# A change to a kernel

A Trainium2 kernel in raw Bass. Each change is traced through the code before it is run; then its result is given, and at the end why.

## The kernel

This version passes the check below. Parts that the changes do not touch are left out, as marked.

~~~python
import math
import concourse.bass as bass
from concourse import mybir
from contextlib import ExitStack
FP32 = mybir.dt.float32
BF16 = mybir.dt.bfloat16
U32 = mybir.dt.uint32
ALU = mybir.AluOpType
ACT = mybir.ActivationFunctionType
AX = mybir.AxisListType
P = 128
D = 256
DC = D // P
# ... lines 14 to 17 left out
IC = INNER // P
STATE = 16
TAPS = 4
RANK = DK
LAYERS = 2
FFN = 704
FC = -(-FFN // P)
BLOCK = 16
EPS = 1e-5
STEP_BITS = 0x40800000
MAGIC = 1.5 * 2.0 ** 22
MAGIC_STEP = 0.75 * 2.0 ** 22
BANK = 512
def ge(eng, sem, value):
    if not (isinstance(value, int) and value <= 0):
        eng.wait_ge(sem, value)
# ... lines 34 to 39 left out
    def plus(self, k):
        return Tile(self.j + (self.u + k) // 2, (self.u + k) % 2)
class Steps:
    def __init__(self, eng, sem, base=0):
        self.eng, self.sem, self.base, self.n = eng, sem, base, 0
    def issued(self, ins):
        ins.then_inc(self.sem, 1)
        self.n += 1
    def wait(self):
        self.eng.wait_ge(self.sem, self.base + self.n)
    def __call__(self, ins):
        self.issued(ins)
        self.wait()
# ... lines 53 to 56 left out
    for step, src, out, tmp, amax, scale, inv, rows, width in jobs:
        step.issued(v.tensor_reduce(amax, blocks(src), axis=AX.X, op=ALU.max, apply_absolute_value=True))
    for step, src, out, tmp, amax, scale, inv, rows, width in jobs:
        step.wait()
        step.issued(v.tensor_scalar(scale, amax, 1.0 / 6.0, 1e-12, ALU.mult, ALU.max))
    for step, src, out, tmp, amax, scale, inv, rows, width in jobs:
        step.wait()
        step.issued(v.tensor_scalar(amax, scale, 1.0 + 2.0 ** -22, None, ALU.mult))
    for step, src, out, tmp, amax, scale, inv, rows, width in jobs:
        step.wait()
        step.issued(v.reciprocal(inv, amax))
    for step, src, out, tmp, amax, scale, inv, rows, width in jobs:
# ... lines 69 to 71 left out
    for step, src, out, tmp, amax, scale, inv, rows, width in jobs:
        step.wait()
        step.issued(v.tensor_scalar(tmp.bitcast(U32), out.bitcast(U32), 0x7F800000, None, ALU.bitwise_and))
    for step, src, out, tmp, amax, scale, inv, rows, width in jobs:
        step.wait()
        step.issued(v.tensor_scalar(tmp, tmp, 1.0, 1.5 * 2.0 ** 22, ALU.max, ALU.mult))
    for step, src, out, tmp, amax, scale, inv, rows, width in jobs:
        step.wait()
        step.issued(v.tensor_tensor(out, out, tmp, ALU.add))
    for step, src, out, tmp, amax, scale, inv, rows, width in jobs:
# ... lines 82 to 104 left out
def turn_weights(nc, name, ident, jobs):
    with ExitStack() as ctx:
        wide = max(src.shape[1] for src, _, _ in jobs)
        raw = ctx.enter_context(nc.sbuf_tensor(f"{name}_raw", [P, 2, wide], FP32))
        made = ctx.enter_context(nc.sbuf_tensor(f"{name}_made", [P, 2, wide], FP32))
        tmp = ctx.enter_context(nc.sbuf_tensor(f"{name}_tmp", [P, wide], FP32))
        amax = ctx.enter_context(nc.sbuf_tensor(f"{name}_amax", [P, wide // BLOCK], FP32))
        scale = ctx.enter_context(nc.sbuf_tensor(f"{name}_scale", [P, wide // BLOCK], FP32))
        inv = ctx.enter_context(nc.sbuf_tensor(f"{name}_inv", [P, wide // BLOCK], FP32))
        turned = ctx.enter_context(nc.psum_tensor(f"{name}_turned", [P, 2, 2 * BANK], FP32))
        loaded = [ctx.enter_context(nc.semaphore(f"{name}_loaded{i}")) for i in range(2)]
        chain = ctx.enter_context(nc.semaphore(f"{name}_chain"))
# ... lines 117 to 147 left out
        def _(pe):
            for k, (src, _, dests) in enumerate(jobs):
# ... lines 150 to 152 left out
                for c in range(len(dests)):
                    cw = min(P, w - c * P)
# ... lines 155 to 158 left out
        def _(act):
            for k, (src, _, dests) in enumerate(jobs):
                r, w = src.shape
                act.wait_ge(flipped, k + 1)
                for c, dest in enumerate(dests):
                    cw = min(P, w - c * P)
                    last = nc.scalar.activation(dest, turned[0:cw, k % 2, c * P:c * P + r], ACT.Copy)
                last.then_inc(kept, 1)
def modulation_phase(nc, name, cond, w_mod, ident, mods, columns):
    batches = cond.shape[0]
    W = w_mod.shape[1]
    sems = []
    with ExitStack() as ctx:
        def sb(n, shape, dt=FP32):
            return ctx.enter_context(nc.sbuf_tensor(f"{name}_{n}", shape, dt))
        def sem(n):
            sems.append(ctx.enter_context(nc.semaphore(f"{name}_{n}")))
            return sems[-1]
# ... lines 177 to 184 left out
        mod_ps = ctx.enter_context(nc.psum_tensor(f"{name}_mod_ps", [batches, W], FP32))
        s_c, s_w, s_act, s_cT, s_cTs = sem("c_loaded"), sem("w_loaded"), sem("silu"), sem("cT"), sem("cT_kept")
        s_mod, s_chain, s_row, s_store = sem("mod_done"), sem("chain"), sem("rows"), sem("stored")
# ... lines 188 to 231 left out
        def _(dve):
            dve.wait_ge(s_mod, 1)
            step = Steps(dve, s_chain)
            for a in range(2):
                shift, scale, gate = (mod_ps[:, (3 * a + k) * D:(3 * a + k + 1) * D] for k in range(3))
# ... lines 237 to 265 left out
def position_tables(nc, relT, relT_back, w_pk, w_pq, b_pk, b_pq, scale, split_dram,
                    key_ext, query_ext, key_edge, query_edge, head_mask, table_dram):
    sems = []
    with ExitStack() as ctx:
        def sb(n, shape, dt=FP32):
            return ctx.enter_context(nc.sbuf_tensor(f"pos_{n}", shape, dt))
        def sem(n):
            sems.append(ctx.enter_context(nc.semaphore(f"pos_{n}")))
            return sems[-1]
        rel = sb("rel", [P, 2, DC, EXT])
        w = sb("w", [P, 2, DC, D])
        bias = sb("bias", [P, 2, DC])
# ... lines 278 to 289 left out
        def _(sp):
            for k, (r, ww, b) in enumerate(((relT, w_pk, b_pk), (relT_back, w_pq, b_pq))):
                sp.dma_start(rel[:, k, :, :], r.rearrange("(c p) u -> p c u", p=P)).then_inc(s_in, 16)
                sp.dma_start(w[:, k, :, :], ww.rearrange("(c p) n -> p c n", p=P)).then_inc(s_in, 16)
                sp.dma_start(bias[:, k, :], b).then_inc(s_in, 16)
# ... lines 295 to 325 left out
        def _(act):
            ge(act, s_in, 16 * 6)
            nc.scalar.activation(bias[:, 1, :], bias[:, 1, :], ACT.Copy, scale=scale).then_inc(s_bias, 1)
            ge(act, s_bias, 1)
            for k in range(2):
                for f in range(DC):
                    ge(act, s_mm, k * DC + f + 1)
                    nc.scalar.activation(full[:, k, f, :], ps[:, k, f, :], ACT.Identity,
                                         bias=bias[:, k, f:f + 1], scale=scale if k else 1.0).then_inc(s_full, 1)
# ... lines 335 to 346 left out
        def _(dve):
            step = Steps(dve, s_chain)
            ge(dve, s_mask, 3)
            for k, edge, ends in ((0, key_edge, (0, EXT - 2)), (1, query_edge, (EXT - 2, 0))):
                for f in range(DC):
# ... lines 352 to 355 left out
                    for j, (to, width, first) in enumerate(DIFFERENCES[k]):
                        at = ends[j if k == 0 else 1 - j]
# ... lines 358 to 364 left out
def attention_stage(nc, x, columns, wqT, wkT, wvT, bq, bk, bv, scale, ident, key_edge, query_edge,
                    q_st, kl_st, kr_st, v_st, batches):
    T = x.shape[0] // batches
# ... lines 368 to 371 left out
    with ExitStack() as ctx:
        def sb(n, shape, dt=FP32):
            return ctx.enter_context(nc.sbuf_tensor(f"st_{n}", shape, dt))
        def pb(n, shape, dt=FP32):
            return ctx.enter_context(nc.psum_tensor(f"st_{n}", shape, dt))
        def sem(n):
            sems.append(ctx.enter_context(nc.semaphore(f"st_{n}")))
            return sems[-1]
        w = sb("w", [P, 3, DC, D])
        bias = sb("bias", [P, 2, DC])
# ... lines 382 to 395 left out
        edge = sb("edge", [2 * HEADS, 2, T])
# ... lines 397 to 408 left out
        s_e, s_edge, s_echain, s_eparts = sem("e"), sem("edge"), sem("echain"), sem("eparts")
# ... lines 410 to 415 left out
        def run(eng, batch):
            batch(Tile(0, 0), True, True, True)
            batch(Tile(0, 1), True, True, True)
            with eng.Fori(1, batches // 2 - 1) as j:
                batch(Tile(j, 0), False, True, True)
                batch(Tile(j, 1), False, True, True)
            batch(Tile(batches // 2 - 1, 0), False, True, False)
            batch(Tile(batches // 2 - 1, 1), False, False, False)
# ... lines 424 to 426 left out
        def _(sp):
            def load_x(t):
                ge(sp, s_xn, (t.n - 1) * TT)
                sp.dma_start(xt[:, t.u, :, :], x[bass.ds(t.n * T, T), :].rearrange("(t p) d -> p t d", p=P)).then_inc(s_x[t.u], 16)
            load_x(Tile(0, 0))
            for k, ww in enumerate((wqT, wkT, wvT)):
                sp.dma_start(w[:, k, :, :], ww.rearrange("(c p) n -> p c n", p=P)).then_inc(s_w, 16)
            for k, b in enumerate((bq, bk)):
                sp.dma_start(bias[:, k, :], b).then_inc(s_w, 16)
            sp.dma_start(bv_row[:, :], bv.unsqueeze(0).to_broadcast([P, D])).then_inc(s_w, 16)
            load_x(Tile(0, 1))
            ge(sp, s_ones, 2)
            for st, row, what in ((q_st, AT_ONE, 0), (kl_st, AT_Q0, 0), (kl_st, AT_Q1, 1),
                                  (kr_st, AT_Q0, 1), (kr_st, AT_Q1, 0)):
                for r in range(3):
                    for first in range(0, BH, P):
                        n = min(P, BH - first)
# ... lines 444 to 451 stand in the diff
                        for st in dests:
                            for j, s in enumerate(which):
                                row = j * DK + c * HALF_DK
# ... lines 455 to 463 left out
                    sp.dma_start(st[heads, AT_ONE:AT_ONE + 3, :],
                                 edge_parts[e * HEADS:(e + 1) * HEADS, u, 1, :, :]).then_inc(s_store[u], 16)
                ge(sp, s_vpad, 2)
# ... lines 467 to 472 stand in the diff
                ge(sp, s_x[u], 16 * batches // 2)
            ge(sp, s_const, 16 * 15 * -(-BH // P))
            for st in (q_st, kl_st, kr_st, v_st):
# ... lines 476 to 478 left out
        def _(pool):
# ... lines 480 to 489 left out
            def batch(t, first, more, load):
                if more:
                    scale_of(t.n + 1)
            run(pool, batch)
        @block.vector
        def _(dve):
            def norm_stats(t):
# ... lines 497 to 507 left out
                nc.vector.tensor_scalar(rstd[:, 0, :], mv[:, :, 1], EPS, None, ALU.add).then_inc(s_ve, 1)
                ge(dve, s_hT, b * TT)
                nc.vector.tensor_scalar(col[:, :, :].unsqueeze(3), columns[:, :, :, bass.ds(b, 1)], 1.0, None,
                                        ALU.mult).then_inc(s_col, 1)
            def normalize(t):
# ... lines 513 to 515 left out
                for i in range(TT):
                    nc.vector.tensor_scalar(xn[:, i, :], xt[:, t.u, i, :], mv[:, i, 0:1], rstd[:, 1, i:i + 1],
                                            ALU.subtract, ALU.mult).then_inc(s_xn, 1)
# ... lines 519 to 522 left out
            def batch(t, first, more, load):
# ... lines 524 to 550 left out
                for i in range(TT):
                    dve.wait_ge(s_v, b * TT + i + 1)
                    nc.vector.tensor_tensor(v_out[:, u, :, i, 0:DK], v_ps[:, i % 2, 0:D].rearrange("p (h d) -> p h d", d=DK),
                                            bv_row[:, :].rearrange("p (h d) -> p h d", d=DK),
                                            ALU.add).then_inc(s_vout, 1)
# ... lines 556 to 603 left out
        def _(act):
# ... lines 605 to 616 left out
            nc.scalar.activation(bias[:, 0, :], bias[:, 0, :], ACT.Copy, scale=scale).then_inc(s_bias, 1)
            ge(act, s_bias, 1)
            def batch(t, first, more, load):
                b = t.n
                for side in range(2):
                    for f in range(DC):
                        for g in range(NH):
# ... lines 624 to 627 left out
                            nc.scalar.activation(full[:, side, f, g * BANK:(g + 1) * BANK], qk_ps[:, k % 2, :],
                                                 ACT.Identity, bias=bias[:, side, f:f + 1],
                                                 scale=1.0 if side else scale).then_inc(s_full, 1)
                for side in range(2):
                    for g in range(NH):
# ... lines 633 to 635 left out
                        nc.scalar.activation(edge[:, side, g * BANK:(g + 1) * BANK], e_ps[0:2 * HEADS, (side * NH + g) % 2, :],
                                             ACT.Copy).then_inc(s_edge, 1)
# ... lines 638 to 640 left out
def attention_loop(nc, ident, key_ext, query_ext, q_st, kl_st, kr_st, v_st, table_dram, ctx_dram, heads, T):
# ... lines 642 to 646 left out
    PARTS = tuple((t, t + 2) for t in range(0, TT, 2))
# ... lines 648 to 653 left out
    with ExitStack() as ctx:
        def sb(n, shape, dt=FP32):
            return ctx.enter_context(nc.sbuf_tensor(f"at_{n}", shape, dt))
        def pb(n, shape, dt=FP32):
            return ctx.enter_context(nc.psum_tensor(f"at_{n}", shape, dt))
        def sem(n):
            sems.append(ctx.enter_context(nc.semaphore(f"at_{n}")))
            return sems[-1]
# ... lines 662 to 693 left out
        def _(sp):
# ... lines 695 to 701 left out
            def store_tables(n1, u1, t):
                ge(sp, s_tab, n1 * NE + 2 * t + 2)
                part = [t < z for _, z in PARTS].index(True)
# ... lines 705 to 865 left out
        def _(act):
            def keep_table(n1, e):
                act.wait_ge(s_E, n1 * NE + e + 1)
                part = [e < 2 * z for _, z in PARTS].index(True)
                ge(act, s_tw[part], n1 * (16 * (PARTS[part][1] - PARTS[part][0])))
                nc.scalar.activation(tab[:, e, :], e_ps[:, 0:BAND], ACT.Copy).then_inc(s_tab, 1)
            def exps(m1, i):
                ge(act, s_max, m1 + 1)
                ge(act, s_T, m1 * 2 - 2)
                nc.scalar.activation(probs[:, i % 2, :], s_ps[:, i % 2, :], ACT.Exp, bias=nmax[:, i % 2:i % 2 + 1],
                                     scale=1.0).then_inc(s_exp, 1)
# ... lines 877 to 907 left out
        def _(dve):
            def maxima(m1, i, u):
# ... lines 910 to 914 left out
                nc.vector.tensor_tensor(near, near, skew[:, u, 0, i, c0:c0 + (hi - lo) * P], ALU.add).then_inc(s_add, 1)
                ge(dve, s_add, m1 + 1)
                nc.vector.tensor_reduce(nmax[:, b:b + 1], s_ps[:, b, :], axis=AX.X, op=ALU.max, negate=True).then_inc(s_max, 1)
# ... lines 918 to 924 left out
            def normalise(group, n0, u0, more=1):
# ... lines 926 to 929 left out
                nc.vector.reciprocal(share[:, :], summed[:, :, DK]).then_inc(s_share, 1)
                ge(dve, s_share, done + 1)
                o = out[:, u0, group * GROUP * DK:(group + 1) * GROUP * DK].rearrange("p (t d) -> p t d", d=DK)
                nc.vector.tensor_tensor(o, summed[:, :, 0:DK], share[:, :].unsqueeze(2).to_broadcast([P, GROUP, DK]),
                                        ALU.mult).then_inc(s_out, 1)
            lanes = ident[:, :].rearrange("p (a d) -> p d a", d=VW)
            nc.vector.tensor_reduce(pick[:, :], lanes, axis=AX.X, op=ALU.add).then_inc(s_pick, 1)
# ... lines 937 to 955 left out
def attention_output(nc, x_in, x_out, mods, ctx_dram, woT, bo, ident, batches):
    T = x_in.shape[0] // batches
    TT = T // P
    sems = []
    with ExitStack() as ctx:
        def sb(n, shape, dt=FP32):
            return ctx.enter_context(nc.sbuf_tensor(f"ao_{n}", shape, dt))
        def sem(n):
            sems.append(ctx.enter_context(nc.semaphore(f"ao_{n}")))
            return sems[-1]
# ... lines 966 to 981 left out
        def _(sp):
            sp.dma_start(w[:, :, :], woT.rearrange("(c p) n -> p c n", p=P)).then_inc(s_w, 16)
            sp.dma_start(bo_row[:, :], bo.unsqueeze(0).to_broadcast([P, D])).then_inc(s_w, 16)
            for b in range(batches):
                sp.dma_start(gate[:, b, :], mods[b, 2:3, :].to_broadcast([P, D])).then_inc(s_w, 16)
# ... lines 987 to 1004 left out
        def _(dve):
            ge(dve, s_w, 16 * (2 + batches))
            def batch(b):
# ... lines 1008 to 1013 left out
                for t in range(TT):
                    ge(dve, s_o, b * TT + t + 1)
                    nc.vector.tensor_tensor(res[:, t % 2, :], o_ps[:, t % 2, 0:D], bo_row[:, :], ALU.add).then_inc(s_b, 1)
                    ge(dve, s_b, b * TT + t + 1)
                    nc.vector.tensor_tensor(res[:, t % 2, :], res[:, t % 2, :],
                                            gate[:, bass.ds(b, 1), :].rearrange("p a d -> p (a d)"), ALU.mult).then_inc(s_g, 1)
                    ge(dve, s_g, b * TT + t + 1)
                    nc.vector.tensor_tensor(yt[:, t, :], res[:, t % 2, :], xt[:, t, :], ALU.add).then_inc(s_y, 1)
# ... lines 1022 to 1050 left out
        def _(act):
            def batch(b):
                for t in range(TT):
                    ge(act, s_T, b * TT + t + 1)
                    ge(act, s_o, b * TT + max(0, t - 1))
                    nc.scalar.activation(tokT[:, t % 2, :, :], t_ps[:, t % 2, 0:D].rearrange("p (c q) -> p c q", q=P),
                                         ACT.Copy).then_inc(s_tokT, 1)
# ... lines 1058 to 1061 left out
def attention_phase(nc, x_in, x_out, mods, columns, a, ident, batches):
    T = x_in.shape[0] // batches
    TT = T // P
    BH = batches * HEADS
    scale = 1.0 / math.sqrt(DK * 3)
# ... lines 1067 to 1073 left out
    with ExitStack() as ctx:
        def sb(n, shape, dt=FP32):
            return ctx.enter_context(nc.sbuf_tensor(f"att_{n}", shape, dt))
# ... lines 1077 to 1081 left out
        position_tables(nc, a["relT"], a["relT_back"], a["WpkT"], a["WpqT"], a["bpk"], a["bpq"], scale, split,
                        key_ext, query_ext, key_edge, query_edge, head_mask, tables)
        attention_stage(nc, x_in, columns, a["WqT"], a["WkT"], a["WvT"], a["bq"], a["bk"], a["bv"], scale, ident,
                        key_edge, query_edge, q_st, kl_st, kr_st, v_st, batches)
        attention_loop(nc, ident, key_ext, query_ext, q_st, kl_st, kr_st, v_st, tables, ctx_dram, BH, T)
    attention_output(nc, x_in, x_out, mods, ctx_dram, a["WoT"], a["bo"], ident, batches)
def ffn_phase(nc, name, x_in, x_out, mods, w_gate, w_up, w_down, ident, batches):
# ... lines 1089 to 1091 left out
    HALF = FFN // 2
    sems = []
    with ExitStack() as ctx:
        def sb(n, shape, dt=FP32):
            return ctx.enter_context(nc.sbuf_tensor(f"{name}_{n}", shape, dt))
        def pb(n, shape, dt=FP32):
            return ctx.enter_context(nc.psum_tensor(f"{name}_{n}", shape, dt))
        def sem(n):
            sems.append(ctx.enter_context(nc.semaphore(f"{name}_{n}")))
            return sems[-1]
# ... lines 1102 to 1116 stand in the diff
        stats = sb("stats", [P, 6])
        mean_var = sb("mean_var", [P, 2])
        rstd = sb("rstd", [P, 2])
# ... lines 1120 to 1122 left out
        magic = sb("magic", [P, 1])
        xn = sb("xn", [P, 2, D])
        xq = sb("xq", [P, 2, D])
        xtmp, htmp = sb("xtmp", [P, D]), sb("htmp", [P, FFN])
        xamax, hamax = sb("xamax", [P, 2, D // BLOCK]), sb("hamax", [P, 2, FFN // BLOCK])
        xstride, hstride = sb("xstride", [P, D // BLOCK]), sb("hstride", [P, FFN // BLOCK])
        xscale, hscale = sb("xscale", [P, D // BLOCK]), sb("hscale", [P, FFN // BLOCK])
        xinv, hinv = sb("xinv", [P, D // BLOCK]), sb("hinv", [P, FFN // BLOCK])
        xqT = sb("xqT", [P, 2, DC, P])
        gate = sb("gate", [P, 2, FFN])
        h = sb("h", [P, FFN])
        hq = sb("hq", [P, 2, FFN])
        hqT = sb("hqT", [P, 2, FC, P])
        res = sb("res", [P, 2, D])
        gu_ps = pb("gu_ps", [P, 4, BANK])
# ... lines 1138 to 1143 stand in the diff
        s_stats, s_mv, s_vareps = sem("stats"), sem("mean_var_done"), sem("vareps")
        s_rstd, s_centered, s_scaled, s_xn = sem("rstd_done"), sem("centered"), sem("scaled"), sem("xn_done")
        s_xchain, s_hchain, s_xq, s_xT, s_xqT = sem("xchain"), sem("hchain"), sem("xq_done"), sem("xT_done"), sem("xqT_done")
        s_gate, s_gu, s_silu, s_h, s_hq = sem("gate_done"), sem("gate_up_done"), sem("silu_done"), sem("h_done"), sem("hq_done")
        s_hT, s_hqT, s_out = sem("hT_done"), sem("hqT_done"), sem("out_done")
        s_gated, s_res = sem("gated"), sem("res_done")
        s_xscale, s_hscale = sem("xscale_done"), sem("hscale_done")
# ... lines 1151 to 1156 stand in the diff
        yt = x_out.rearrange("(n p) d -> n p d", p=P)
# ... lines 1158 to 1165 stand in the diff
                    body(Tile(j, u), *stages(4))
            for n in range(tiles - 4, tiles + 2):
                body(Tile(n // 2, n % 2), *stages(n))
        def mod_row(tile, kind):
            return mod[:, bass.ds(tile.j // pairs_per_batch, 1), kind, :].rearrange("p a d -> p (a d)")
        ctx.callback(clear_semaphores, nc, sems)
# ... lines 1172 to 1179 stand in the diff
            def load_xr(t):
                ge(sp, s_res, t.n - 1)
                sp.dma_start(xr[:, t.u, :], xt[t.n]).then_inc(s_xr[t.u], 16)
            def store(t):
                sp.wait_ge(s_res, t.n + 1)
                sp.dma_start(yt[t.n], res[:, t.u, :]).then_inc(s_store[t.u], 16)
# ... lines 1186 to 1191 stand in the diff
                load_xr(t.plus(1))
                if more:
                    load_x(t.plus(6))
# ... lines 1195 to 1206 left out
                sp.wait_ge(s_store[u], 16 * (tiles // 2))
        @block.gpsimd
        def _(pool):
# ... lines 1210 to 1217 stand in the diff
                    ge(pool, s_xq, t2.n)
                    pool.wait_ge(s_xchain, t2.n * QSTEPS + 1)
                if ahead:
                    k, u = t3.n, t3.u
                    pool.wait_ge(s_centered, k + 1)
                    pool.tensor_tensor(xn[:, u, :], xn[:, u, :], mod_row(t3, 0), ALU.mult).then_inc(s_scaled, 1)
                if norm:
                    pool.tensor_scalar(xscale[:, :], xamax[:, t2.u, :], 1.0 / 6.0, 1e-12, ALU.mult, ALU.max).then_inc(s_xscale, 1)
                if ahead:
                    k, u = t3.n, t3.u
                    pool.wait_ge(s_scaled, k + 1)
                    pool.tensor_tensor(xn[:, u, :], xn[:, u, :], mod_row(t3, 1), ALU.add).then_inc(s_xn, 1)
# ... lines 1230 to 1232 left out
                if last:
# ... lines 1234 to 1236 left out
                    pool.tensor_tensor(res[:, u, :], res[:, u, :], xr[:, u, :], ALU.add).then_inc(s_res, 1)
                if middle:
                    pool.tensor_scalar(hscale[:, :], hamax[:, t.u, :], 1.0 / 6.0, 1e-12, ALU.mult, ALU.max).then_inc(s_hscale, 1)
                if early:
# ... lines 1241 to 1243 left out
                    pool.tensor_tensor(rstd[:, 0:1], mean_var[:, 1:2], eps[:, :], ALU.add).then_inc(s_vareps, 1)
                    pool.tensor_scalar(shift[:, :], mean_var[:, 0:1], -1.0, None, ALU.mult)
# ... lines 1246 to 1248 left out
                    pool.tensor_tensor(shift[:, :], shift[:, :], rstd[:, 1:2], ALU.mult).then_inc(s_shift, 1)
# ... lines 1250 to 1254 left out
                if middle:
                    k, u = t.n, t.u
# ... lines 1257 to 1267 stand in the diff
                t4, t2, t0 = t.plus(4), t.plus(2), t.plus(-2)
                if norm:
                    k, u = t2.n, t2.u
                    xs, xd = xn[:, u, :], xq[:, u, :]
                    xstep = Steps(dve, s_xchain, k * QSTEPS)
                    dve.wait_ge(s_xn, k + 1)
                    ge(dve, s_xq, k - 1)
                    xstep.issued(v.tensor_reduce(xamax[:, u, :], blocks(xs), axis=AX.X, op=ALU.max, apply_absolute_value=True))
                if middle:
                    k, u = t.n, t.u
                    hd = hq[:, u, :]
                    hstep = Steps(dve, s_hchain, k * QSTEPS)
                    dve.wait_ge(s_gu, k + 1)
                    dve.wait_ge(s_silu, k + 1)
                    v.tensor_tensor(h[:, :].rearrange("p (a w) -> p a w", a=2),
                                    gate[:, u, :].rearrange("p (a w) -> p a w", a=2),
                                    gu_ps[:, 2:4, 0:HALF], ALU.mult).then_inc(s_h, 1)
                if norm:
                    xstep.wait()
                    xstep.issued(v.tensor_scalar(xstride[:, :], xamax[:, t2.u, :], TIGHT / 6.0, TIGHT * 1e-12, ALU.mult, ALU.max))
                if middle:
                    dve.wait_ge(s_h, t.n + 1)
                    ge(dve, s_hq, t.n - 1)
                    hstep.issued(v.tensor_reduce(hamax[:, t.u, :], blocks(h[:, :]), axis=AX.X, op=ALU.max, apply_absolute_value=True))
# ... lines 1292 to 1313 left out
                if middle:
                    hstep.wait()
                    ge(dve, s_hT, t.n - 1)
                    hstep.issued(v.tensor_tensor(blocks(hd), blocks(h[:, :]),
                                                 hinv[:, :].unsqueeze(2).to_broadcast([P, FFN // BLOCK, BLOCK]), ALU.mult))
# ... lines 1319 to 1323 left out
                if middle:
                    hstep.wait()
                    hstep.issued(v.tensor_scalar(htmp[:, :].bitcast(U32), hd.bitcast(U32), STEP_BITS, None, ALU.bitwise_and))
                if last:
# ... lines 1328 to 1330 left out
                    v.tensor_tensor(res[:, u, :], out_ps[:, 0:D], mod_row(t0, 2), ALU.mult).then_inc(s_gated, 1)
                if norm:
                    dve.wait_ge(s_xstep, t2.n + 1)
                    xstep.issued(v.tensor_tensor(xd, xd, xtmp[:, :], ALU.add))
                    xstep.wait()
                    xstep.issued(v.tensor_tensor(xd, xd, xtmp[:, :], ALU.subtract))
                if middle:
                    dve.wait_ge(s_hstep, t.n + 1)
# ... lines 1339 to 1347 stand in the diff
                    k, u = t0.n, t0.u
                    pe.wait_ge(s_hqT, k + 1)
                    ge(pe, s_gated, k)
                    for c in range(FC):
                        cw = min(P, FFN - c * P)
                        mm = nc.tensor.matmul(out_ps[:, 0:D], hqT[0:cw, u, c, :], wd[0:cw, c, :],
                                              start=(c == 0), stop=(c == FC - 1))
                    mm.then_inc(s_out, 1)
                if turn:
# ... lines 1357 to 1360 left out
                    for c in range(DC):
                        mm = nc.tensor.transpose(xT_ps[:, c * P:(c + 1) * P], xq[:, u, c * P:(c + 1) * P],
                                                 ident[:, :])
                    mm.then_inc(s_xT, 1)
                if hturn:
# ... lines 1366 to 1369 left out
                    for c in range(FC):
                        cw = min(P, FFN - c * P)
                        mm = nc.tensor.transpose(hT_ps[0:cw, c * P:(c + 1) * P], hq[:, u, c * P:c * P + cw],
                                                 ident[:, :])
                    mm.then_inc(s_hT, 1)
                if turn:
# ... lines 1376 to 1379 left out
                    for w, at in ((wg, 0), (wu, 2)):
                        for a in range(2):
                            for c in range(DC):
                                mm = nc.tensor.matmul(gu_ps[:, at + a, 0:HALF], xqT[:, u, c, :],
# ... lines 1384 to 1393 stand in the diff
                    k, u = t1.n, t1.u
                    act.wait_ge(s_xT, k + 1)
                    ge(act, s_gu, k - 1)
                    nc.scalar.activation(xqT[:, u, :, :], xT_ps[:, 0:D].rearrange("p (c t) -> p c t", t=P), ACT.Copy).then_inc(s_xqT, 1)
                if ahead:
# ... lines 1399 to 1402 left out
                    nc.scalar.activation(xn[:, u, :], x[:, u, :], ACT.Identity, bias=shift[:, :],
                                         scale=rstd[:, 1:2]).then_inc(s_centered, 1)
                if norm:
                    act.wait_ge(s_xchain, t.plus(2).n * QSTEPS + AT_MASK)
                    nc.scalar.activation(xtmp[:, :], xtmp[:, :], ACT.Identity, bias=magic[:, :],
                                         scale=MAGIC_STEP).then_inc(s_xstep, 1)
                if hturn:
# ... lines 1410 to 1413 left out
                    whole = (FC - 1) * P
                    nc.scalar.activation(hqT[:, u, 0:FC - 1, :], hT_ps[:, 0:whole].rearrange("p (c t) -> p c t", t=P), ACT.Copy)
                    cw = FFN - whole
                    nc.scalar.activation(hqT[0:cw, u, FC - 1, :], hT_ps[0:cw, whole:whole + P],
                                         ACT.Copy).then_inc(s_hqT, 1)
                if middle:
                    act.wait_ge(s_hchain, t.n * QSTEPS + AT_MASK)
                    nc.scalar.activation(htmp[:, :], htmp[:, :], ACT.Identity, bias=magic[:, :],
                                         scale=MAGIC_STEP).then_inc(s_hstep, 1)
                if turn:
                    t1 = t.plus(1)
                    k, u = t1.n, t1.u
                    act.wait_ge(s_gate, k + 1)
# ... lines 1427 to 1433 stand in the diff
AT_CONV, AT_CONV_ACT = (7, 22, 28, 34), (16, 31, 37, 43)
AT_OUT, AT_OUT_ACT = (11, 13, 16, 18), (17, 19, 22, 24)
AT_DTK, AT_DTK_ACT = (52, 2, 15, 32), (56, 8, 21, 38)
# ... lines 1437 to 1448 left out
TIMES_C_POOL = tuple(s for s in range(IC * STATE) if s * 18 // (IC * STATE) != (s + 1) * 18 // (IC * STATE))
POOL_LAG = 3
def slots_before(s, pool):
    return sum((i in TIMES_C_POOL) == pool for i in range(s))
# ... lines 1453 to 1458 left out
    def plus(self, k):
        t = super().plus(k)
        return Item(t.j, t.u, None if self.n_static is None else self.n_static + k)
def first_body(k):
    return k.n_static == -1
def mamba_weights(nc, name, w, layer, ident, wx, diag, skip, wz, xpT, dtT, outT, cols, a_neg):
    sems = []
    with ExitStack() as ctx:
        taps = ctx.enter_context(nc.sbuf_tensor(f"{name}_taps", [P, IC, TAPS], FP32))
        a_exp = ctx.enter_context(nc.sbuf_tensor(f"{name}_a_exp", [P, IC, STATE], FP32))
        for n in ("loaded", "exp_done", "weights_made"):
            sems.append(ctx.enter_context(nc.semaphore(f"{name}_{n}")))
        loaded, exp_done, made = sems
# ... lines 1472 to 1490 left out
        def _(dve):
# ... lines 1492 to 1497 left out
            nc.vector.tensor_scalar(a_neg[:, :, :], a_exp[:, :, :], -1.0, None, ALU.mult).then_inc(made, 1)
            dve.wait_ge(made, 1)
def mamba_layer(nc, name, layer, x_src, x_base, x_dst, mods, w, ident, batches):
    T = x_src.shape[0] // batches
    assert T == 2 * BANK
    items = 2 * batches
    QT = BANK // P
    first, last = layer == 0, layer == LAYERS - 1
    bc_dram = nc.dram_tensor(f"{name}_bc_rows", (2, 2 * STATE, BANK), FP32, kind="Internal").ap()
    with ExitStack() as ctx:
        def sb(n, shape, dt=FP32):
            return ctx.enter_context(nc.sbuf_tensor(f"{name}_{n}", shape, dt))
        def pb(n, shape, dt=FP32):
            return ctx.enter_context(nc.psum_tensor(f"{name}_{n}", shape, dt))
        sems = []
        def sem(n):
            sems.append(ctx.enter_context(nc.semaphore(f"{name}_{n}")))
            return sems[-1]
# ... lines 1516 to 1526 left out
        mod = sb("mod", [P, nrow, D])
        ln = sb("ln", [P, 2, D])
        src = sb("src", [P, QT, D])
# ... lines 1530 to 1542 left out
        edge = sb("edge", [P, IC, TAPS - 1])
# ... lines 1544 to 1564 left out
        s_const, s_set, s_mod = sem("const_loaded"), sem("const_set"), sem("mod_loaded")
# ... lines 1566 to 1585 left out
        RING = [("T", 0, 1), ("T", 1, 1), ("dt", 1, 0), ("xc", 0, 1), ("xc", 1, 1), ("conv", 0, 1), ("out", 0, -1),
# ... lines 1587 to 1591 left out
        def ring_bank(kind, i, k, rel):
            at = RING.index((kind, i, rel))
            return (at + len(RING) * k.u) % 2
        def ring_free(pe, kind, i, k, rel, head, scan, tail):
            here = {1: head, 0: scan, -1: tail}
            at = RING.index((kind, i, rel)) - 2
# ... lines 1598 to 1617 left out
        def run(eng, body):
            body(Item(-1, 0, -2), True, False, False, False)
            body(Item(-1, 1, -1), True, True, False, False)
            body(Item(0, 0, 0), True, True, True, False)
            if items > 2:
                body(Item(0, 1, 1), True, True, True, True)
                body(Item(1, 0, 2), True, True, True, True)
            if items > 4:
                with eng.Fori(1, items // 2 - 1) as j:
                    body(Item(j, 1), True, True, True, True)
                    body(Item(j + 1, 0), True, True, True, True)
            body(Item(items // 2 - 1, 1, items - 1), False, False, True, True)
            body(Item(items // 2, 0, items), False, False, False, True)
# ... lines 1631 to 1633 left out
        def _(sp):
# ... lines 1635 to 1646 left out
            def body(k, ahead, head, scan, tail):
# ... lines 1648 to 1680 left out
        def _(pool):
# ... lines 1682 to 1688 left out
            def norm_scale(t, side, done):
                at = t.n * 2
# ... lines 1691 to 1696 left out
            def body(k, ahead, head, scan, tail):
# ... lines 1698 to 1748 left out
        def _(dve):
# ... lines 1750 to 1779 left out
            def body(k, ahead, head, scan, tail):
# ... lines 1781 to 1847 left out
        def _(pe):
            def body(k, ahead, head, scan, tail):
# ... lines 1850 to 1930 left out
        def _(act):
            nc.scalar.preload_act_table_set(EXP_LN)
            act.wait_ge(s_set, 6)
            def body(k, ahead, head, scan, tail):
# ... lines 1935 to 1951 left out
                def center(x, side, half):
                    for i in range(half * rows, half * rows + rows):
                        ins = nc.scalar.activation(x[:, i, :], x[:, i, :], ACT.Identity, bias=shift[:, side, i:i + 1],
                                                   scale=rstd[:, side, 1, i:i + 1])
                    return ins
                for s in range(SLOTS):
                    c, n = divmod(s, STATE)
                    if scan:
# ... lines 1960 to 1962 left out
                        nc.scalar.activation(dA[:, s % DA_RING, :], dt[:, c, :], ACT.Exp,
                                             scale=a_neg[:, c, n:n + 1]).then_inc(s_dA, 1)
# ... lines 1965 to 2042 left out
    mods = [dram(f"mods{i}", (batches, 2, 3, D)) for i in range(2)]
    x1, x2, x_mid, x3 = (dram(n, (tokens, D)) for n in ("x1", "x2", "x_mid", "x3"))
    with ExitStack() as ctx:
        ident = ctx.enter_context(nc.sbuf_tensor("ident", [P, P], FP32))
# ... lines 2047 to 2060 left out
    batches, T, _ = arr["L0_attn_x"].shape
# ... lines 2062 to 2079 left out
    for n, src in (("inT", "in_proj_w"), ("xpT", "x_proj_w"), ("dtT", "dt_proj_w"),
                   ("outT", "out_proj_w")):
# ... lines 2082 to 2091 left out
~~~

## The check

Each version is built for the chip and then run in the instruction-level simulator with its race detector on. The run must end, and the outputs must be finite and agree with the reference within bounds. A version can fail by a data race, a semaphore race, a deadlock, NaN or inf, wrong values, a read of memory that it has not written, or a refusal by the build. The simulator fills memory that was never written with NaN and refuses most reads of bytes that still belong to an earlier tile.

## Change 1, to the kernel above

~~~diff
--- before.py
+++ after.py
@@ -444,8 +444,6 @@
                         sp.dma_start(st[first:first + n, row + r, :], ones[0:n, what, :]).then_inc(s_const, 16)
             def batch(t, first, more, load):
                 b, u = t.n, t.u
-                if load:
-                    load_x(t.plus(2))
                 for side, (which, dests) in enumerate(((SPLIT_Q, (q_st,)), (SPLIT_K, (kl_st, kr_st)))):
                     for c in range(DC):
                         sp.wait_ge(s_parts, b * NPROJ + side * DC * NH + (c + 1) * NH)
@@ -467,6 +465,8 @@
                 sp.wait_ge(s_vout, (b + 1) * TT)
                 sp.dma_start(v_st[heads, :, :].rearrange("h p n -> p h n"),
                              v_out[:, u, :, :, :].rearrange("p h t d -> p h (t d)")).then_inc(s_store[u], 16)
+                if load:
+                    load_x(t.plus(2))
             run(sp, batch)
             for u in range(2):
                 ge(sp, s_store[u], ROUND * batches // 2)
@@ -1102,15 +1102,23 @@
         wg = sb("wg", [P, DC, FFN])
         wu = sb("wu", [P, DC, FFN])
         wd = sb("wd", [P, FC, D])
-        jobs = []
-        for w, t in ((w_gate, wg), (w_up, wu)):
-            for r in range(0, FFN, P):
-                n = min(P, FFN - r)
-                jobs.append((w[r:r + n, :], "fp4", [t[:, c, r:r + n] for c in range(DC)]))
-        for r in range(0, D, P):
-            jobs.append((w_down[r:r + P, :], "fp4",
-                         [wd[0:min(P, FFN - c * P), c, r:r + P] for c in range(FC)]))
-        turn_weights(nc, f"{name}_w", ident, jobs)
+        edge = FFN // P * P
+        tail = FFN - edge
+        widths = (FFN, FFN, edge // P * D, edge // P * D, D)
+        starts = tuple(sum(widths[:k]) for k in range(len(widths)))
+        jobs = len(widths)
+        raw = sb("w_raw", [P, sum(widths)])
+        made = sb("w_made", [P, sum(widths)])
+        wtmp = sb("w_tmp", [P, sum(widths)])
+        wamax, wstride, winv, wscale = (sb(n, [P, sum(widths) // BLOCK]) for n in ("w_amax", "w_stride", "w_inv", "w_scale"))
+        def part(a, k):
+            return a[:, starts[k]:starts[k] + widths[k]]
+        def blocks_of(a):
+            return a.rearrange("p (n k) -> p n k", k=BLOCK)
+        def part_blocks(a, k):
+            return a[:, starts[k] // BLOCK:(starts[k] + widths[k]) // BLOCK]
+        def spread(a, k):
+            return part_blocks(a, k).unsqueeze(2).to_broadcast([P, widths[k] // BLOCK, BLOCK])
         mod = sb("mod", [P, batches, 3, D])
         x = sb("x", [P, 2, D])
         xr = sb("xr", [P, 2, D])
@@ -1138,6 +1146,8 @@
         xT_ps = pb("xT_ps", [P, BANK])
         hT_ps = pb("hT_ps", [P, 2 * BANK])
         out_ps = pb("out_ps", [P, BANK])
+        turned_up = gu_ps[:, :, :].rearrange("p (c a) w -> p c (a w)", c=DC)
+        turned_down = gu_ps[:, 0:2, :].rearrange("p a w -> p (a w)")
         s_mod, s_half = sem("mod_loaded"), sem("half_set")
         s_x = [sem(f"x_loaded{i}") for i in range(2)]
         s_xr = [sem(f"xr_loaded{i}") for i in range(2)]
@@ -1151,6 +1161,10 @@
         s_shift, s_magic = sem("shift_done"), sem("magic_set")
         s_xstep, s_hstep = sem("xstep_done"), sem("hstep_done")
         s_store = [sem(f"stored{i}") for i in range(2)]
+        s_raw = [sem(f"weights_loaded{k}") for k in range(jobs)]
+        s_wfront, s_wstep, s_wback, s_wscale = sem("wfront"), sem("wstep"), sem("wback"), sem("wscale")
+        s_wq, s_wT, s_wkept = sem("wq"), sem("wT"), sem("w_kept")
+        FRONT, BACK = 5, 2
         QSTEPS, AT_MASK = 7, 5
         TIGHT = 1.0 + 2.0 ** -22
         xt = x_in.rearrange("(n p) d -> n p d", p=P)
@@ -1158,8 +1172,12 @@
         pairs_per_batch = per_batch // 2
         def stages(n):
             return [0 <= n + ahead < tiles for ahead in (4, 3, 2, 1, 0, -1, -2)]
-        def run(eng, body):
+        def run(eng, body, prepare):
+            for k in range(2):
+                prepare(k)
             for n in range(-4, 4):
+                if n + 6 <= jobs:
+                    prepare(n + 6)
                 body(Tile(n // 2, n % 2), *stages(n))
             with eng.Fori(2, tiles // 2 - 2) as j:
                 for u in range(2):
@@ -1172,8 +1190,8 @@
         block = ctx.enter_context(nc.Block())
         @block.sync
         def _(sp):
-            sp.dma_start(mod[:, :, :, :].rearrange("p b k d -> p b (k d)"), mods.rearrange("b k d -> b (k d)")
-                         .unsqueeze(0).to_broadcast([P, batches, 3 * D])).then_inc(s_mod, 16)
+            for k in range(2):
+                sp.dma_start(part(raw, k), w_down[k * P:(k + 1) * P, :]).then_inc(s_raw[k], 16)
             def load_x(t):
                 ge(sp, s_centered, t.n - 1)
                 sp.dma_start(x[:, t.u, :], xt[t.n]).then_inc(s_x[t.u], 16)
@@ -1186,6 +1204,13 @@
             load_x(Tile(0, 0))
             load_x(Tile(0, 1))
             load_xr(Tile(0, 0))
+            for k, w in ((2, w_gate), (3, w_up)):
+                sp.dma_start(part(raw, k).rearrange("p (i d) -> p i d", d=D),
+                             w[0:edge, :].rearrange("(i p) d -> p i d", p=P)).then_inc(s_raw[k], 16)
+            for at, w in ((0, w_gate), (tail, w_up)):
+                sp.dma_start(part(raw, 4)[at:at + tail, :], w[edge:FFN, :]).then_inc(s_raw[4], 16)
+            sp.dma_start(mod[:, :, :, :].rearrange("p b k d -> p b (k d)"), mods.rearrange("b k d -> b (k d)")
+                         .unsqueeze(0).to_broadcast([P, batches, 3 * D])).then_inc(s_mod, 16)
             for t in range(2, 6):
                 load_x(Tile(t // 2, t % 2))
             def turn(t, more):
@@ -1210,8 +1235,19 @@
             pool.memset(magic[:, :], MAGIC).then_inc(s_magic, 1)
             pool.memset(half[:, :], -0.5).then_inc(s_half, 1)
             pool.memset(eps[:, :], EPS).then_inc(s_half, 1)
-            pool.wait_ge(s_mod, 16)
             pool.wait_ge(s_half, 2)
+            def prepare(k):
+                if k < jobs:
+                    pool.wait_ge(s_wfront, FRONT * k + 1)
+                    pool.tensor_scalar(part_blocks(wscale, k), part_blocks(wamax, k), 1.0 / 6.0, 1e-12,
+                                       ALU.mult, ALU.max).then_inc(s_wscale, 1)
+                if k > 0:
+                    pool.wait_ge(s_wscale, k)
+                    pool.wait_ge(s_wback, BACK * k)
+                    out = blocks_of(part(made, k - 1))
+                    pool.tensor_tensor(out, out, spread(wscale, k - 1), ALU.mult).then_inc(s_wq, 1)
+                if k == 3:
+                    pool.wait_ge(s_mod, 16)
             def body(t, early, ahead, norm, turn, middle, hturn, last):
                 t4, t3, t2, t0 = t.plus(4), t.plus(3), t.plus(2), t.plus(-2)
                 if norm:
@@ -1257,11 +1293,29 @@
                     pool.wait_ge(s_hscale, k + 1)
                     pool.wait_ge(s_hchain, (k + 1) * QSTEPS)
                     fp4_scale(pool, hq[:, u, :], hscale[:, :], P, FFN).then_inc(s_hq, 1)
-            run(pool, body)
+            run(pool, body, prepare)
         @block.vector
         def _(dve):
-            dve.wait_ge(s_mod, 16)
             v = nc.vector
+            def prepare(k):
+                if k < jobs:
+                    front = Steps(dve, s_wfront, FRONT * k)
+                    src, out = part(raw, k), part(made, k)
+                    dve.wait_ge(s_raw[k], 32 if k == 4 else 16)
+                    front(v.tensor_reduce(part_blocks(wamax, k), blocks_of(src), axis=AX.X, op=ALU.max, apply_absolute_value=True))
+                    front(v.tensor_scalar(part_blocks(wstride, k), part_blocks(wamax, k), TIGHT / 6.0, TIGHT * 1e-12,
+                                          ALU.mult, ALU.max))
+                    front(v.reciprocal(part_blocks(winv, k), part_blocks(wstride, k)))
+                    front(v.tensor_tensor(blocks_of(out), blocks_of(src), spread(winv, k), ALU.mult))
+                    front.issued(v.tensor_scalar(part(wtmp, k).bitcast(U32), out.bitcast(U32), STEP_BITS, None, ALU.bitwise_and))
+                if k > 0:
+                    back = Steps(dve, s_wback, BACK * (k - 1))
+                    out, tmp = part(made, k - 1), part(wtmp, k - 1)
+                    dve.wait_ge(s_wstep, k)
+                    back(v.tensor_tensor(out, out, tmp, ALU.add))
+                    back.issued(v.tensor_tensor(out, out, tmp, ALU.subtract))
+                if k == jobs:
+                    dve.wait_ge(s_mod, 16)
             def blocks(a):
                 return a.rearrange("p (n k) -> p n k", k=BLOCK)
             def body(t, early, ahead, norm, turn, middle, hturn, last):
@@ -1339,9 +1393,31 @@
                     hstep.issued(v.tensor_tensor(hd, hd, htmp[:, :], ALU.add))
                     hstep.wait()
                     hstep.issued(v.tensor_tensor(hd, hd, htmp[:, :], ALU.subtract))
-            run(dve, body)
+            run(dve, body, prepare)
         @block.tensor
         def _(pe):
+            def prepare(k):
+                if k == 0:
+                    return
+                m = k - 1
+                w = part(made, m)
+                pe.wait_ge(s_wq, m + 1)
+                ge(pe, s_wkept, m)
+                if m < 2:
+                    for c in range(FC):
+                        cw = min(P, FFN - c * P)
+                        mm = nc.tensor.transpose(turned_down[0:cw, c * P:(c + 1) * P], w[:, c * P:c * P + cw], ident[:, :])
+                elif m < 4:
+                    for i in range(edge // P):
+                        for c in range(DC):
+                            mm = nc.tensor.transpose(turned_up[:, c, i * P:(i + 1) * P],
+                                                     w[:, i * D + c * P:i * D + (c + 1) * P], ident[:, :])
+                else:
+                    for c in range(DC):
+                        mm = nc.tensor.transpose(turned_up[:, c, 0:P], w[:, c * P:(c + 1) * P], ident[:, :])
+                mm.then_inc(s_wT, 1)
+                if k == jobs:
+                    pe.wait_ge(s_wkept, jobs)
             def body(t, early, ahead, norm, turn, middle, hturn, last):
                 if last:
                     t0 = t.plus(-2)
@@ -1384,10 +1460,29 @@
                                                       w[:, c, a * HALF:(a + 1) * HALF],
                                                       start=(c == 0), stop=(c == DC - 1))
                         mm.then_inc(s_gate if at == 0 else s_gu, 1)
-            run(pe, body)
+            run(pe, body, prepare)
         @block.scalar
         def _(act):
             act.wait_ge(s_magic, 1)
+            def prepare(k):
+                if k < jobs:
+                    act.wait_ge(s_wfront, FRONT * (k + 1))
+                    nc.scalar.activation(part(wtmp, k), part(wtmp, k), ACT.Identity, bias=magic[:, :],
+                                         scale=MAGIC_STEP).then_inc(s_wstep, 1)
+                if k == 0:
+                    return
+                m = k - 1
+                act.wait_ge(s_wT, m + 1)
+                if m < 2:
+                    nc.scalar.activation(wd[:, 0:FC - 1, m * P:(m + 1) * P],
+                                         turned_down[:, 0:edge].rearrange("p (c t) -> p c t", t=P), ACT.Copy)
+                    keep = nc.scalar.activation(wd[0:tail, FC - 1, m * P:(m + 1) * P], turned_down[0:tail, edge:edge + P], ACT.Copy)
+                elif m < 4:
+                    keep = nc.scalar.activation((wg if m == 2 else wu)[:, :, 0:edge], turned_up[:, :, 0:edge], ACT.Copy)
+                else:
+                    nc.scalar.activation(wg[:, :, edge:FFN], turned_up[:, :, 0:tail], ACT.Copy)
+                    keep = nc.scalar.activation(wu[:, :, edge:FFN], turned_up[:, :, tail:2 * tail], ACT.Copy)
+                keep.then_inc(s_wkept, 1)
             def body(t, early, ahead, norm, turn, middle, hturn, last):
                 if turn:
                     t1 = t.plus(1)
@@ -1427,7 +1522,7 @@
                     ge(act, s_h, k - 1)
                     nc.scalar.activation(gate[:, u, :].rearrange("p (a w) -> p a w", a=2),
                                          gu_ps[:, 0:2, 0:HALF], ACT.Silu).then_inc(s_silu, 1)
-            run(act, body)
+            run(act, body, prepare)
 SLOTS = IC * STATE
 AT_T, AT_T_ACT = (0, 1), (5, 6)
 AT_XC, AT_XC_ACT = (3, 5, 20, 26), (9, 11, 27, 33)
~~~

### Trace

**Step 1. Inventory, in diff order.**
- Attention stage, SP: `load_x(t.plus(2))` moves from the head to the tail of `batch`. It touches `xt`, `s_x`, `s_xn`.
- FFN setup: `turn_weights` goes. `raw`, `made`, `wtmp` and four block arrays arrive, with views by `part`, `part_blocks` and `spread`.
- PSUM: `turned_up` and `turned_down` are views of `gu_ps` (4 banks).
- Semaphores: five `s_raw`, plus `s_wfront`, `s_wstep`, `s_wback`, `s_wscale`, `s_wq`, `s_wT`, `s_wkept`.
- `run` takes `prepare` and calls it before the early bodies.
- SP: weight DMAs; the `mod` DMA moves later.
- Pool, DVE, PE and ACT each get a `prepare`; the `s_mod` waits move.

**Step 2. Moved load, reuse.** Does the load of tile b+2 still wait for the readers of its buffer? `ge(sp, s_xn, (t.n - 1) * TT)` asks for (b+1)*TT, so batches 0..b are normalised. The wait travelled with the call.

**Step 3. Moved load, deadlock.** Can batch b need x that SP has not fetched? Tiles 0 and 1 are loaded before `run`. Tile 2 is issued at the end of SP's batch 0, after `sp.wait_ge(s_vout, (b + 1) * TT)`, that is TT. The printed lookahead is one (`scale_of(t.n + 1)`), so tile 2 is first wanted in batch 1, while `s_vout` for batch 0 comes from DVE's batch 0. The last load, from Tile(batches//2-2, 1), fetches the last tile, so the final `s_x` count is unchanged. The cost is prefetch distance. DVE's lookahead lines are partly left out; the flags `more` and `load` agree with this.

**Step 4. Shapes.** FFN = 704 gives edge = 640, tail = 64, FC = 6. Widths are 704, 704, 1280, 1280, 256; the sum is 4224 and starts are 0, 704, 1408, 2688, 3968. All divide by 16. The three big arrays take 50,688 bytes per partition and the four small ones 4,224. The printed FFN tensors come to roughly 65 KB before `mod`, which takes 3,072 bytes per batch. `batches` is not printed, so the total cannot be formed; 16 batches would leave ample room under the roughly 208 KiB usable.

**Step 5. Is all of `raw` written before it is read?** Jobs 0 and 1 take 128 rows of `w_down`, 704 wide. Jobs 2 and 3 put row i*128+p at partition p, block i, for i = 0..4. Job 4 fills partitions 0..63 from the gate tail and 64..127 from the up tail. Two DMAs raise `s_raw[4]` to 32, and DVE waits `32 if k == 4 else 16`. Per the Trainium skill's DMA page, only full increments mean that data landed; these totals are full, with one semaphore per job.

**Step 6. Quantisation.** Is the masked step equivalent to the old max form? After division |value| ≤ 6. The mask 0x40800000 yields 2.0 on [2,4), 4.0 on [4,8), and 0 or 2^-126 below 2. ACT forms 1.5·2^22, 3·2^22 or 4.5·2^22. The old magic for [4,8) was 6·2^22, but both it and 4.5·2^22 exceed 2^24 and round to steps of 2. The grid is the same 0.5, 1, 2. `wscale` lacks TIGHT and `wstride` has it, as in the old chain.

**Step 7. DVE order.** `front(...)` waits after each of four operations. The unwaited mask is the fifth. ACT waits `FRONT * (k + 1)`: 5 for job 0, 25 for job 4. The back add for job k-1 waits `s_wstep` ≥ k, which follows ACT, which followed the mask; so both `wtmp` and the mask's read of `out` are settled. The final subtract has no local wait, but Pool waits `BACK * k`: 2, 4, ... 10. Every semaphore here has one incrementing engine and rises in order.

**Step 8. Pool.** The scale for job k waits `FRONT * k + 1`, which is the reduction. The multiply for k-1 waits `s_wscale` ≥ k, reached by the previous `prepare` on this queue. All operands are SBUF, so the ban on GpSimd touching PSUM is respected, and inputs share partitions.

**Step 9. PSUM.** Could transposes overwrite a result ACT is reading? PE waits `ge(pe, s_wkept, m)` before job m; ACT waits `s_wT` ≥ m+1 before reading. The PSUM page warns about any two engines in one bank × quadrant, and these waits separate them wholly. Each 128-column output stays inside a bank, since 512 is a multiple of 128. The `wd` tail reads `turned_down[0:tail, 640:768]`, exactly the rows written with cw = 64. The increment on the last transpose suffices: the PSUM page says matmuls complete in program order. ACT's two reads per job precede an increment on the second, and that page gives ScalarE a strict FIFO queue.

**Step 10. Layout.** `turned_up[:, c, i*128..]` holds features c*128.. by rows i*128.., matching `wg[:, c, f]`. The job 4 transposes hold gate in columns 0..63 and up in 64..127, matching `0:tail` and `tail:2 * tail`. `wd` receives [f, d] at d = m*128. Rows 64..127 of its last chunk stay unwritten, and `wd[0:cw, c, :]` skips them.

**Step 11. `gu_ps` shared with the body.** The first gate and up matmuls come with `turn` at n = -1. `prepare(5)` precedes that body and ends with `pe.wait_ge(s_wkept, jobs)`, so the views are drained and `wg`, `wu`, `wd` are all written. That closes both the bank conflict and the early weight read.

**Step 12. Calls and cross-engine cycles.** `run` gives prepare 0, 1, then 2 to 5 before bodies n = -4..-1; n = 0 asks for 6 and is refused. In `prepare(1)` DVE needs `s_wstep` 1 from ACT's `prepare(0)`; Pool then raises `s_wq`, PE `s_wT`, and ACT, which has already issued its step for job 1, proceeds. The later trips repeat this, because ACT issues its step before waiting on `s_wT`. With bodies between: Pool's body -3 needs `s_centered` from ACT's body -3, which follows ACT's `prepare(3)`; that needs Pool's `prepare(3)`, earlier than Pool's body. At n = -2 the DVE and ACT exchange on `s_xchain`/`s_xstep` comes after `prepare(4)` on both. No cycle appears. SP's `load_x(2)` waits on centering, but every weight and `mod` DMA is issued ahead of it.

**Step 13. Moved `s_mod` waits.** Pool first uses `mod_row` under `ahead` at n = -3; `prepare(3)` waits `s_mod` just before. DVE uses it under `last` from n = 2; `prepare(5)` waits. `magic` is guarded by ACT's `s_magic` wait.

**Step 14. Weighing.** The riskiest new access is the reuse of `gu_ps` for weight transposes, closed by `pe.wait_ge(s_wkept, jobs)` and `ge(pe, s_wkept, m)`. What remains open is the space total for an unprinted batch count and the left-out lookahead lines. The forecast is that the version passes.

Verdict before the run: it passes the check (chance of passing: 83 in 100).

### Result

The version passed the check. It also gave the right result on a Trainium2 chip.

## Why change 1 passed

A near version failed with a data race:

~~~text
RaceCondition: Single-core race (core 0)
READ(f0_mod) without proper synchronization with prior op WRITE(f0_mod) that updates f0_mod_loaded to 16, but this READ only waited on f0_mod_loaded >= 0. The prior op is SDMA packets on HWDGE queue of SP (qSPDynamicHW) engines 0,1,2,3,4,5,6,7,8,9,10,11,12,13,14,15 (#4188 on engine 0).
Prior Instruction I-6799 :  SP DMACopy out=[dt.float32@f0_mod_set:[[6144, 128], [768, 8], [1, 768]]] in=[dt.float32@mods0_set+768:[[0, 128], [1536, 8], [1, 768]]] queue=qSPDynamicHW mode=Copy oob_is_err=True cce_op=AluOpType.bypass single_packet=False ant_dge_precooked=True  update:S[f0_mod_loaded]+=16
[cut]
~~~

From that version to this one:

~~~diff
--- before.py
+++ after.py
@@ -1247,5 +1247,5 @@
                     out = blocks_of(part(made, k - 1))
                     pool.tensor_tensor(out, out, spread(wscale, k - 1), ALU.mult).then_inc(s_wq, 1)
-                if k == jobs:
+                if k == 3:
                     pool.wait_ge(s_mod, 16)
             def body(t, early, ahead, norm, turn, middle, hturn, last):
~~~

The easiest break is the moved wait on `mod`. The kernel before had `pool.wait_ge(s_mod, 16)` near the top of Pool's block, ahead of every body. Now Pool can start weight work before `mod` arrives, because the wait sits inside `prepare`.

By `stages`, `ahead` turns true at n = -3, and Pool then reads `mod_row(t3, 0)` and `mod_row(t3, 1)`. `run` calls `prepare(n + 6)` just before each early body, so `prepare(3)` precedes body -3, and `if k == 3:` places the wait ahead of the first read.

With `if k == jobs:` the wait falls in `prepare(5)`, before body -1. Bodies -3 and -2 then read `mod` unordered. The message fits: a READ of `f0_mod` "only waited on f0_mod_loaded >= 0" against SP's DMA I-6799. It does not name the reading instruction; likely it is Pool's multiply by `mod_row(t3, 0)`.

The rule comes from the Trainium skill's DMA page and the message: a DMA's data has landed only at its full increment, so the wait that guards a reader must be for all of it, here 16. DVE may keep its wait at `k == jobs`, because its first `mod_row` use is under `last`, at n = 2.

The trace in hindsight. The forecast was right. Step 13 decided it: "Pool first uses `mod_row` under `ahead` at n = -3; `prepare(3)` waits `s_mod` just before." The near version's race bears that out.

Step 4 is false where it says the printed FFN tensors come to "roughly 65 KB before `mod`". Added up from `wg` to `res`, they are about 55,000 bytes per partition. Step 9 also speaks of ACT's "two reads per job", but jobs 2 and 3 have one read each, which itself carries the increment, so the conclusion stands.

Step 4's open space total is settled by the build. The message shows 8 batches, hence 24,576 bytes for `mod`. The pass also settles the left-out lookahead of the attention stage for this run.

To carry over. When an entry wait on a DMA is moved into a staged prologue, find each engine's first read of that buffer by running the stage flags by hand, and check that the wait comes before that trip on that same engine.
